# A change to a kernel

A Trainium2 kernel in raw Bass. Each change is traced through the code before it is run; then its result is given, and at the end why.

## The inputs

The reference program's inputs, by name, type and shape:

~~~text
x: float32 [128, 32, 256]
itok_B_1_198: int32 [128]
itok_Bx257_0_4111: int32 [128, 257]
itok_B_37_3939: int32 [128]
itok_B_0_7: int32 [128]
fside_8xS_0: float32 [8, 32]
L0_cond_weights: float32 [200, 32, 32]
L1_cond_Wq: float32 [256, 256]
L1_cond_Wk: float32 [128, 256]
L1_cond_Wv: float32 [128, 256]
L1_cond_Wo: float32 [256, 256]
L1_cond_q_norm_scale: float32 [32]
L1_cond_k_norm_scale: float32 [32]
L1_cond_k_blocks: float32 [4112, 4, 16, 32]
L1_cond_v_blocks: float32 [4112, 4, 16, 32]
L2_cond_weights: float32 [8, 32, 32]
L3_cond_weights: float32 [8, 32, 32]
~~~

## The kernel

This version passes the check below. Parts that the changes do not touch are left out, as marked.

~~~python
import math
from contextlib import ExitStack
import numpy as np
import concourse.bass as bass
from concourse import mybir
F32 = mybir.dt.float32
I32 = mybir.dt.int32
ALU = mybir.AluOpType
ACT = mybir.ActivationFunctionType
AX = mybir.AxisListType
P = 128
B, T, D = 128, 32, 256
H, G, HD = 8, 4, 32
GSZ = H // G
BLOCK, WINDOW = 16, 128
SUBJ = 8
EPS = 1e-6
TB = P // T
NT = B // TB
SPAN = WINDOW // BLOCK
NI = 3
SLOTS = SPAN + NI
JH = (SLOTS + 1) // 2
WS = 2 * JH
GB = 8
NG = B // GB
WP = GB * WS
WPX = (2 * GB - 1) * JH + 8
KEYS = WS * BLOCK
BE = G * BLOCK * HD
FAR = 1.0e6
MASKED = 2.0 ** 100
HEADS = H + G
QK = HEADS * HD
QKV = QK + G * HD
C_ID, C_BM, C_KAP, C_INV, C_IOTA, C_ITEM = 0, 128, 132, 132 + KEYS, 148 + KEYS, 148 + KEYS + 388
C_END = C_ITEM + NI
def constants():
    c = np.zeros((P, C_END), np.float32)
    p = np.arange(P)
    c[:, C_ID:C_ID + P] = np.eye(P)
    c[:, C_BM:C_BM + TB] = (p[:, None] // T == np.arange(TB))
    h, r, o, j = np.meshgrid(np.arange(2), np.arange(4), np.arange(4), np.arange(JH), indexing="ij")
    c[:, C_KAP:C_KAP + KEYS] = MASKED * ((JH * h + j) * BLOCK + 4 * o + r).reshape(-1)
    half = HD // 2
    c[:, C_INV:C_INV + half] = np.float32(1.0) / np.float32(10000.0) ** (np.arange(half, dtype=np.float32) / np.float32(half))
    c[:, C_IOTA:C_IOTA + 388] = np.arange(388)
    c[:, C_ITEM:C_ITEM + NI] = NI * p[:, None] + np.arange(NI)
    return c
def valid(index, count):
    return not isinstance(index, int) or 0 <= index < count
def wait(eng, sem, value):
    if not isinstance(value, int) or value > 0:
        eng.wait_ge(sem, value)
def wait_first(eng, sem, value, passed):
    wait(eng, sem, value)
    if not isinstance(value, int):
        eng.sem_inc(passed, 1)
def build(nc, x, conditions, tables, kv_lens, subjects, bias, w0, w2, w2t, w3, wqkv, wo, q_scale, k_scale,
          k_cache, v_cache, consts, out):
    NBLK = tables.shape[1]
    NCACHE = k_cache.shape[0]
    ctx = ExitStack()
    with ctx:
        def sb(name, shape, dt=F32):
            return ctx.enter_context(nc.sbuf_tensor(name, shape, dt))
        def sem(name):
            return ctx.enter_context(nc.semaphore(name))
        d_w = [nc.dram_tensor(f"d_w{k}", (B, T * T), F32).ap() for k in range(2)]
        d_w23 = nc.dram_tensor("d_w23", (SUBJ, T * T), F32).ap()
        d_item = nc.dram_tensor("d_item", (B, NI), F32).ap()
        d_m1 = nc.dram_tensor("d_m1", (P, P), F32).ap()
        d_m2 = nc.dram_tensor("d_m2", (P, P), F32).ap()
        d_win = nc.dram_tensor("d_win", (2, B, WS), F32).ap()
        new_rows = nc.dram_tensor("new_rows", (B * NI * BLOCK, 2 * G * HD), F32).ap()
        patched = [nc.dram_tensor(f"patched_{k}", (B * NI, BE), F32).ap() for k in "kv"]
        xall = sb("xall", [P, NT, D])
# ... lines 78 to 83 left out
        cst = sb("cst", [P, C_END])
# ... lines 85 to 95 left out
        arena = sb("arena", [P, 4, 2, BE])
# ... lines 97 to 103 left out
        inv = cst[:, C_INV:C_INV + HD // 2]
        def iota(n, first=0):
            return cst[:, C_IOTA + first:C_IOTA + first + n]
        WORK = 10240
        work = sb("work", [P, WORK])
        small = sb("small", [P, 512])
        smalli = sb("smalli", [P, 16], I32)
        at = [0]
        def cut(n):
            a = work[:, at[0]:at[0] + n]
            at[0] += n
            assert at[0] <= WORK, at[0]
            return a
        tabs = wc[1][:, :, :].rearrange("p n d -> p (n d)")
        tab_f, tab_i, pick = tabs[:, 0:NBLK], tabs[:, NBLK:2 * NBLK].bitcast(I32), tabs[:, 2 * NBLK:3 * NBLK]
        pre = arena[:, 3].rearrange("p a e -> p (a e)")
        pat = [0]
        def pcut(n):
            a = pre[:, pat[0]:pat[0] + n]
            pat[0] += n
            assert pat[0] <= 2 * BE, pat[0]
            return a
        zero_row = pcut(2 * G * HD)
        item_row = pcut(B * NI)
        same = pcut(NI * B * NI).rearrange("p (s i) -> p s i", s=NI)
        later_flat = pcut(NI * B * NI)
        later = later_flat.rearrange("p (s i) -> p s i", s=NI)
        spread = later_flat[:, 0:T * BLOCK]
        last_num = pcut(B * NI)
        ones = pcut(P)
        m1 = pcut(P)
        m2 = pcut(P)
        pack = pcut(32 + 32 + 64 + 64 + 2 * WS)
        p_tok, p_pos = pack[:, 0:32], pack[:, 32:64]
        p_up = pack[:, 64:128].rearrange("p (h t) -> p h t", h=GSZ)
        p_low = pack[:, 128:192].rearrange("p (h t) -> p h t", h=GSZ)
        p_win = pack[:, 192:192 + 2 * WS].rearrange("p (k j) -> p k j", k=2)
        biasg = pcut(T)
        ang, turn = sin[:, :, 1], cos[:, :, :]
        wbd = [cut(P) for _ in range(2)]
# ... lines 144 to 168 left out
        kv_i, f_i, s_i, sub_i, con_i = (smalli[:, k:k + 1] for k in range(5))
        blk_i = smalli[:, 8:8 + NI]
        kv_f, f_f, s_f, f32_f, low_f = (small[:, k:k + 1] for k in range(5))
        eps_c = small[:, 5:6]
        sidx = small[:, 8:8 + SLOTS]
        blk = small[:, 24:24 + SLOTS]
        rep = small[:, 40:40 + SLOTS]
        hit = small[:, 56:56 + SLOTS]
        base = small[:, 72:72 + NI]
        fmask = small[:, 80:96]
        cov = small[:, 96:144]
        wins = small[:, 144:192]
        keep = small[:, 192:240]
        cell = small[:, 240:288]
        ft = small[:, 288:320]
        tmp48 = small[:, 320:368]
        miss = small[:, 368:368 + SLOTS]
        ps = [ctx.enter_context(nc.psum_tensor(f"ps{k}", [P, 512], F32)) for k in range(8)]
        s_kv, s_tab, s_cs, s_idx, s_cst = sem("kv_loaded"), sem("tables_loaded"), sem("choices_loaded"), sem("items_stored"), sem("consts_loaded")
        s_x, s_wts, s_scl = sem("x_loaded"), sem("weights_loaded"), sem("scales_loaded")
        s_mixg = [sem(f"mix_gathered{k}") for k in range(2)]
        s_mixd = [sem(f"mix_stored{k}") for k in range(2)]
        s_mix = [sem(f"mix_loaded{k}") for k in range(2)]
        s_biasg = sem("biases_gathered")
        s_itemrow, s_blk, s_blki = sem("item_row_loaded"), sem("blocks_found"), sem("block_indices")
        s_itemg = sem("item_blocks_gathered")
        s_zero, s_zeroed, s_ones = sem("zero_row"), sem("new_rows_zeroed"), sem("ones_ready")
        s_pairs, s_cnt = sem("item_pairs"), sem("later_counts")
        s_counted = sem("counts_read")
        s_early, s_earlyd, s_m1 = sem("positions_ready"), sem("positions_stored"), sem("positions_loaded")
        s_pack, s_packd, s_m = sem("pack_ready"), sem("pack_stored"), sem("matrices_loaded")
        s_mz, s_mt, s_tidx = sem("matrix_cleared"), sem("matrices_transposed"), sem("indices_ready")
        s_trig, s_red = sem("angles_done"), sem("angles_reduced")
        s_dve = sem("vector_step")
        s_wsubj, s_w23p, s_w23s, s_w23d = sem("mixes_loaded_by_subject"), sem("mix_products"), sem("mixes_combined"), sem("combined_mixes_stored")
        s_gain, s_masked = sem("gain_ready"), sem("old_rows_masked")
# ... lines 205 to 228 left out
        xv = x.rearrange("(n b) c t -> (b c) n t", b=TB)
        outv = out.rearrange("(n b) c t -> n (b c) t", b=TB)
        mixv = [d.rearrange("(n b) (c d) -> (b c) n d", b=TB, c=T) for d in d_w]
        rowsv = new_rows.rearrange("(b s o) e -> s b o e", s=NI, o=BLOCK)
        patchedv = [d.rearrange("(b s) e -> s b e", s=NI) for d in patched]
        cachev = [c.rearrange("n g o d -> n (g o d)") for c in (k_cache, v_cache)]
        A_UN = 4
        NU = NG * GB
        block = ctx.enter_context(nc.Block())
        def store_item(sp, s):
            sp.wait_ge(s_addk, 2 * s + 2)
            sp.wait_ge(s_addv, 2 * s + 2)
            for k in range(2):
                sp.dma_start(patchedv[k][s], arena[:, s, k]).then_inc(s_patched, 16)
        def run_b(eng, slot):
            for i in (-1, 0):
                for c in range(16):
                    slot(i, c)
            with eng.Fori(1, NG // 2 - 1) as i:
                for c in range(16):
                    slot(i, c)
            for i in (NG // 2 - 1, NG // 2):
                for c in range(16):
                    slot(i, c)
        def ktr_rows(par, g, r):
            return arena[HD * g:HD * (g + 1), 3, par, 4 * WP * r:4 * WP * (r + 1)]
        def window_columns(bank):
            a = bank[:, 0:4 * WPX].rearrange("p (o m) -> p o m", o=4)
            lap = a[:, :, 0:8].unsqueeze(1).broadcast_to([P, 2 * GB, 4, 8])
            return bass.AP(tensor=lap.tensor, offset=lap.offset, ap=[lap.ap[0], [JH, 2 * GB], lap.ap[2], lap.ap[3]])
        @block.sync
        def _(sp):
            sp.dma_start(kv_i, kv_lens.unsqueeze(1)).then_inc(s_kv, 16)
            sp.dma_start(con_i, conditions.unsqueeze(1)).then_inc(s_cs, 16)
            sp.dma_start(sub_i, subjects.unsqueeze(1)).then_inc(s_cs, 16)
            sp.dma_start(tab_i, tables).then_inc(s_tab, 16)
            sp.wait_ge(s_early, 1)
            sp.dma_start(d_m1[0:32, :].rearrange("n (b t) -> (n b) t", b=TB), p_pos).then_inc(s_earlyd, 16)
            sp.dma_start(d_m1[32:96, :].rearrange("n (b t) -> (n b) t", b=2), pack[:, 64:128]).then_inc(s_earlyd, 16)
            sp.wait_ge(s_biasg, 16)
            sp.dma_start(d_m1[96:128, :].rearrange("n (b t) -> (n b) t", b=TB), biasg).then_inc(s_earlyd, 16)
            sp.wait_ge(s_mixg[0], 16)
            sp.dma_start(d_w[0], xmix[:, :]).then_inc(s_mixd[0], 16)
            sp.wait_ge(s_earlyd, 48)
            sp.dma_start(m1, d_m1).then_inc(s_m1, 16)
            sp.wait_ge(s_mixd[0], 16)
            sp.dma_start(wc[0][:, :, :], mixv[0]).then_inc(s_mix[0], 16)
            sp.wait_ge(s_blk, 1)
            sp.dma_start(d_item, blk[:, SPAN:SLOTS]).then_inc(s_idx, 16)
            sp.wait_ge(s_idx, 16)
            sp.dma_start(item_row, d_item.rearrange("b s -> (b s)").partition_broadcast(P)).then_inc(s_itemrow, 16)
            sp.wait_ge(s_pack, 1)
            sp.dma_start(d_m2[0:32, :].rearrange("n (b t) -> (n b) t", b=TB), p_tok).then_inc(s_packd, 16)
            sp.dma_start(d_m2[32:96, :].rearrange("n (b t) -> (n b) t", b=2), pack[:, 128:192]).then_inc(s_packd, 16)
            for k in range(2):
                sp.dma_start(d_win[k], p_win[:, k]).then_inc(s_packd, 16)
            sp.wait_ge(s_packd, 64)
            sp.wait_ge(s_mz, 1)
            sp.dma_start(m2[0:96, :], d_m2[0:96, :]).then_inc(s_m, 16)
            for k in range(2):
                sp.dma_start(m2[96 + NG * k:96 + NG * (k + 1), 0:WP],
                             d_win[k].rearrange("(n b) j -> n (b j)", b=GB)).then_inc(s_m, 16)
            sp.wait_ge(s_w23s, 2)
            sp.dma_start(d_w23.rearrange("s (c d) -> c s d", c=T), wsubj[:, 3]).then_inc(s_w23d, 16)
            sp.wait_ge(s_mixg[1], 16)
            sp.dma_start(d_w[1], xmix[:, :]).then_inc(s_mixd[1], 16)
            sp.wait_ge(s_mixd[1], 16)
            sp.dma_start(wc[1][:, :, :], mixv[1]).then_inc(s_mix[1], 16)
            for k in range(4):
                sp.wait_ge(s_scat[k], 16 * (NT // 4))
            for w in range(2 * NI):
                s, h = w // 2, w % 2
                if w >= 2:
                    sp.wait_ge(s_addk, w - 1)
                    sp.wait_ge(s_addv, w - 1)
                sp.dma_start(stage[:, w % 2], rowsv[s][:, 8 * h:8 * h + 8, :]).then_inc(s_stage[w % 2], 16)
                if w >= 3 and w % 2:
                    store_item(sp, (w - 3) // 2)
            store_item(sp, NI - 1)
# ... lines 308 to 324 left out
        def _(pool):
            pool.wait_ge(s_cs, 32)
            pool.indirect_dma_start(out=biasg, out_offset=None, in_=bias,
                                    in_offset=bass.IndirectOffsetOnAxis(ap=sub_i, axis=0),
                                    bounds_check=SUBJ - 1, oob_is_err=False).then_inc(s_biasg, 16)
            pool.indirect_dma_start(out=xmix[:, :], out_offset=None, in_=w0.rearrange("n c d -> n (c d)"),
                                    in_offset=bass.IndirectOffsetOnAxis(ap=con_i, axis=0),
                                    bounds_check=w0.shape[0] - 1, oob_is_err=False).then_inc(s_mixg[0], 16)
            pool.memset(m2, 0.0).then_inc(s_mz, 1)
            pool.memset(zero_row, 0.0).then_inc(s_zero, 1)
            pool.memset(ones, 1.0).then_inc(s_ones, 1)
            def expand(dst, src, sm):
                nc.gpsimd.tensor_tensor(dst.rearrange("p (b d) -> p b d", b=TB),
                                        src.unsqueeze(1).broadcast_to([P, TB, T]),
                                        bmask.unsqueeze(2).broadcast_to([P, TB, T]), ALU.mult).then_inc(sm, 1)
            def a_slot(i, c):
                k = A_UN * i + c - 4
                if valid(k, NT):
                    b = (c - 4) % 2
                    pool.wait_ge(s_qn, k + 1)
                    wait(pool, s_rb, k - 1)
                    wait(pool, s_ra, k - 1)
                    nc.gpsimd.tensor_tensor(qg[b], qn[b], gain[:, :, :].rearrange("p h d -> p (h d)"), ALU.mult).then_inc(s_qg, 1)
                k = A_UN * i + c + 1
                if valid(k, NT):
                    wait(pool, s_l0, k - 1)
                    expand(wbd[(c + 1) % 2], wc[0][:, k, :], s_wbd)
                k = A_UN * i + c - 5
                if valid(k, NT):
                    r = (c - 5) % 4
                    pool.wait_ge(s_qr, k + 1)
                    pool.wait_ge(s_v, k + 1)
                    if isinstance(k, int) and k == 0:
                        pool.wait_ge(s_w23d, 16)
                        pool.wait_ge(s_mixd[0], 16)
                        pool.indirect_dma_start(out=xmix[:, :], out_offset=None, in_=d_w23,
                                                in_offset=bass.IndirectOffsetOnAxis(ap=sub_i, axis=0),
                                                bounds_check=SUBJ - 1, oob_is_err=False).then_inc(s_mixg[1], 16)
                        pool.wait_ge(s_zeroed, 48)
                        pool.wait_ge(s_tidx, 1)
                    wait(pool, s_scat[r], 16 * (i + (c - 9) // 4 + 1))
                    nc.gpsimd.tensor_copy(rowi[:, r:r + 1], toki[:, bass.ds(k, 1)]).then_inc(s_ri, 1)
                    wait_first(pool, s_ri, k + 1, s_passed[0])
                    pool.indirect_dma_start(out=new_rows,
                                            out_offset=bass.IndirectOffsetOnAxis(ap=rowi[:, r:r + 1], axis=0),
                                            in_=qkvr[r][:, H * HD:QKV], in_offset=None,
                                            bounds_check=B * NI * BLOCK - 1, oob_is_err=False).then_inc(s_scat[r], 16)
            pool.wait_ge(s_mix[0], 16)
            pool.wait_ge(s_gain, 1)
            expand(wbd[0], wc[0][:, 0, :], s_wbd)
            pool.wait_ge(s_blki, 1)
            pool.wait_ge(s_itemrow, 16)
            for s in range(NI):
                for k in range(2):
                    pool.indirect_dma_start(out=arena[:, s, k], out_offset=None, in_=cachev[k],
                                            in_offset=bass.IndirectOffsetOnAxis(ap=blk_i[:, s:s + 1], axis=0),
                                            bounds_check=NCACHE - 1, oob_is_err=False).then_inc(s_itemg, 16)
            for n in range(3 * A_UN):
                a_slot(n // A_UN, n % A_UN)
            with pool.Fori(3, NT // A_UN - 1) as i:
                for c in range(A_UN):
                    a_slot(i, c)
            for n in range(NT - A_UN, NT + 6):
                a_slot(n // A_UN, n % A_UN)
            for w in range(2 * NI):
                s, h = w // 2, w % 2
                pool.wait_ge(s_stage[w % 2], 16 * (w // 2 + 1))
                pool.wait_ge(s_masked, 4 * NI)
                o = arena[:, s, 1].rearrange("p (g o d) -> p g o d", g=G, o=BLOCK)[:, :, 8 * h:8 * h + 8, :]
                nc.gpsimd.tensor_tensor(o, o, stage[:, w % 2, :, G * HD:2 * G * HD]
                                        .rearrange("p o (g d) -> p g o d", g=G), ALU.add).then_inc(s_addv, 1)
            def b_slot(i, c):
                if c % GB == 0:
                    g, par = 2 * i + c // GB + 2, (c // GB) % 2
                    if valid(g, NG):
# ... lines 400 to 402 left out
                        wait(pool, s_win[par], 32 * (i + 1))
                        nc.gpsimd.tensor_copy(blki[0:WP, par], wini[0:WP, :, bass.ds(g, 1)].rearrange("p k a -> p (k a)")).then_inc(s_bi, 1)
                        wait_first(pool, s_bi, g + 1, s_passed[0])
                        for k in range(2):
                            pool.indirect_dma_start(out=arena[0:WP, par, k], out_offset=None, in_=cachev[k],
                                                    in_offset=bass.IndirectOffsetOnAxis(ap=blki[0:WP, par, 0:1], axis=0),
                                                    bounds_check=NCACHE - 1, oob_is_err=False).then_inc(s_old[par], 16)
                if c % GB == 2:
                    g, par = 2 * i + c // GB + 2, (c // GB) % 2
                    if valid(g, NG):
                        wait_first(pool, s_old[par], 32 * (i + 2), s_passed[0])
                        for k in range(2):
                            pool.indirect_dma_start(out=arena[0:WP, par, k], out_offset=None, in_=patched[k],
                                                    in_offset=bass.IndirectOffsetOnAxis(ap=blki[0:WP, par, 1:2], axis=0),
                                                    bounds_check=B * NI - 1, oob_is_err=False).then_inc(s_win[par], 16)
                if c % GB == 1:
                    g, par = 2 * i + c // GB + 1, (c // GB + 1) % 2
                    if valid(g, NG):
                        wait(pool, s_s, G * (g - 1))
                        if isinstance(g, int) and g == 0:
                            pool.wait_ge(s_qtc, NT)
                        nc.gpsimd.tensor_copy(qs[par], qt[:, bass.ds(2 * g, 2)].rearrange("p n b h t -> p (n b h t)")).then_inc(s_qs, 1)
                if c % 4 == 0:
                    n, par = 4 * i + c // 4 - 1, (c // 4 - 1) % 2
                    if valid(n, NT):
                        wait(pool, s_l2, n - 1)
                        expand(wbd2[par], wc[1][:, bass.ds(n, 1), :].rearrange("p a d -> p (a d)"), s_w23)
            pool.wait_ge(s_qtc, NT)
            pool.wait_ge(s_mix[1], 16)
            for b in range(2):
                nc.gpsimd.memset(prob[b].rearrange("p g h k -> p (g h k)"), 0.0).then_inc(s_pz, 1)
            run_b(pool, b_slot)
        @block.vector
        def _(dve):
            v = nc.vector
            steps = [0]
            def link(ins):
                steps[0] += 1
                ins.then_inc(s_dve, 1)
                dve.wait_ge(s_dve, steps[0])
            dve.wait_ge(s_kv, 16)
            dve.wait_ge(s_cst, 16)
            v.tensor_scalar(f_i, kv_i, BLOCK - 1, None, ALU.bitwise_and)
            link(v.tensor_scalar(s_i, kv_i, int(math.log2(BLOCK)), None, ALU.arith_shift_right))
            v.tensor_copy(kv_f, kv_i)
            v.tensor_copy(f_f, f_i)
            link(v.tensor_copy(s_f, s_i))
            v.tensor_scalar(p_pos, iota(T), kv_f, None, ALU.add)
            v.tensor_scalar(ft, iota(T), f_f, None, ALU.add)
            v.tensor_scalar(low_f, s_f, float(-BLOCK), float(WINDOW - 1), ALU.mult, ALU.add)
            link(v.tensor_scalar(sidx, iota(SLOTS), s_f, float(-SPAN), ALU.add, ALU.add))
            for h in range(GSZ):
                v.tensor_scalar(p_up[:, h], ft, float(WINDOW), None, ALU.add)
                v.tensor_scalar(p_low[:, h], ft, low_f, None, ALU.max)
            link(v.tensor_scalar(sidx, sidx, 0.0, float(NBLK - 1), ALU.max, ALU.min))
            v.sem_inc(s_early, 1)
            dve.wait_ge(s_tab, 16)
            link(v.tensor_copy(tab_f, tab_i))
            for j in range(SLOTS):
                link(v.scalar_tensor_tensor(pick, iota(NBLK), sidx[:, j:j + 1], tab_f, ALU.is_equal, ALU.mult,
                                            accum_out=blk[:, j:j + 1]))
            link(v.tensor_copy(blk_i, blk[:, SPAN:SLOTS]))
            v.sem_inc(s_blk, 1)
            v.sem_inc(s_blki, 1)
            v.memset(eps_c, EPS)
            v.tensor_scalar(f32_f, f_f, float(T), None, ALU.add)
            link(v.tensor_scalar(tmp48, iota(NI * BLOCK), f_f, None, ALU.is_ge))
            v.scalar_tensor_tensor(cov, iota(NI * BLOCK), f32_f, tmp48, ALU.is_lt, ALU.mult)
            v.tensor_scalar(fmask, iota(BLOCK), f_f, None, ALU.is_equal)
            dve.wait_ge(s_scl, 32)
            v.tensor_scalar(gain[:, 0:H, :], scales[:, 0].unsqueeze(1).broadcast_to([P, H, HD]),
                            1.0, 256.0 ** -0.5, ALU.add, ALU.mult)
            link(v.tensor_scalar(gain[:, H:HEADS, :], scales[:, 1].unsqueeze(1).broadcast_to([P, G, HD]),
                                 1.0, None, ALU.add))
            v.sem_inc(s_gain, 1)
            dve.wait_ge(s_mt, 1)
            link(v.tensor_copy(t1[:, :], ps[3][:, 0:P]))
            link(v.tensor_tensor(ang, t1[:, 0:NT].unsqueeze(2).broadcast_to([P, NT, HD // 2]),
                                 inv.unsqueeze(1).broadcast_to([P, NT, HD // 2]), ALU.mult))
            magic = 1.5 * 2.0 ** 23
            c1 = 6.28125
            c2 = float(np.float32(math.floor((2 * math.pi - c1) * 2.0 ** 21) / 2.0 ** 21))
            c3 = float(np.float32(2 * math.pi - c1 - c2))
            link(v.tensor_scalar(turn, ang, 1.0 / (2 * math.pi), magic, ALU.mult, ALU.add))
            link(v.tensor_scalar(turn, turn, magic, None, ALU.subtract))
            for cc in (c1, c2, c3):
                link(v.scalar_tensor_tensor(ang, turn, -cc, ang, ALU.mult, ALU.add))
            lim = 3.1415925
            link(v.tensor_scalar(ang, ang, -lim, lim, ALU.max, ALU.min))
            link(v.scalar_tensor_tensor(turn, ang, -1.0, ang, ALU.mult, ALU.max))
            link(v.tensor_scalar(turn, turn, -1.0, math.pi / 2, ALU.mult, ALU.add))
            v.sem_inc(s_red, 1)
            dve.wait_ge(s_itemrow, 16)
            for s in range(NI):
                ins = v.tensor_scalar(same[:, s], item_row, blk[:, SPAN + s:SPAN + s + 1], None, ALU.is_equal)
            link(ins)
            for s in range(NI):
                ins = v.scalar_tensor_tensor(later[:, s], iota(B * NI), cst[:, C_ITEM + s:C_ITEM + s + 1], same[:, s],
                                             ALU.is_lt, ALU.mult)
            link(ins)
            v.sem_inc(s_pairs, 1)
            dve.wait_ge(s_w23p, 1)
            link(v.tensor_tensor(wsubj[:, 3].rearrange("c s d -> c (s d)"), ps[6][0:T, 0:SUBJ * T],
                                 wsubj[:, 0].rearrange("c s d -> c (s d)"), ALU.add))
            v.sem_inc(s_w23s, 1)
            link(v.tensor_tensor(wsubj[:, 3], wsubj[:, 3], wsubj[:, 2], ALU.add))
            v.sem_inc(s_w23s, 1)
            dve.wait_ge(s_cnt, 1)
            v.scalar_tensor_tensor(wins, ps[0][:, 0:48], 0.0, cov, ALU.is_equal, ALU.mult)
            v.tensor_scalar(keep, ps[1][:, 0:48], 0.0, None, ALU.is_equal)
            link(v.scalar_tensor_tensor(last_num, ps[2][:, 0:B * NI], 0.0, iota(B * NI, 1), ALU.is_equal, ALU.mult))
            v.sem_inc(s_counted, 1)
            for j in range(SLOTS):
                link(v.scalar_tensor_tensor(later_flat[:, 0:B * NI], item_row, blk[:, j:j + 1], last_num,
                                            ALU.is_equal, ALU.mult, accum_out=rep[:, j:j + 1]))
            v.memset(p_win.rearrange("p k j -> p (k j)"), FAR)
            v.tensor_scalar(hit, rep, 0.0, None, ALU.is_gt)
            v.tensor_scalar(base, rep[:, SPAN:SLOTS], float(BLOCK), -float(BLOCK) - FAR, ALU.mult, ALU.add)
            link(v.tensor_scalar(miss, rep, 0.0, None, ALU.is_equal))
            v.scalar_tensor_tensor(p_win[:, 0, 0:SLOTS], hit, FAR, blk, ALU.mult, ALU.add)
            for s in range(NI):
                v.scalar_tensor_tensor(cell[:, 16 * s:16 * s + 16], iota(BLOCK), base[:, s:s + 1],
                                       wins[:, 16 * s:16 * s + 16], ALU.add, ALU.mult)
            link(v.scalar_tensor_tensor(miss, miss, FAR, rep, ALU.mult, ALU.add))
            v.tensor_scalar(p_win[:, 1, 0:SLOTS], miss, -1.0, None, ALU.add)
            lap = cell[:, 0:T].unsqueeze(2).broadcast_to([P, T, BLOCK])
            lap = bass.AP(tensor=lap.tensor, offset=lap.offset, ap=[lap.ap[0], lap.ap[1], [1, BLOCK]])
            link(v.tensor_tensor(spread.rearrange("p (t f) -> p t f", f=BLOCK), lap,
                                 fmask.unsqueeze(1).broadcast_to([P, T, BLOCK]), ALU.mult))
            link(v.tensor_reduce(p_tok, spread.rearrange("p (t f) -> p t f", f=BLOCK), AX.X, ALU.add))
            link(v.tensor_scalar(p_tok, p_tok, FAR, None, ALU.add))
            v.sem_inc(s_pack, 1)
            def late_indices():
                dve.wait_ge(s_mt, 2)
                link(v.tensor_copy(t2[:, :], ps[7][:, 0:P]))
                v.tensor_copy(toki[:, :], t2[:, 0:NT])
                v.tensor_scalar(bounds[:, :, 0], t1[:, 32:96], MASKED, None, ALU.mult)
                v.tensor_copy(wini[:, :, :].rearrange("p k n -> p (k n)"), t2[:, 96:96 + 2 * NG])
                link(v.tensor_scalar(bounds[:, :, 1], t2[:, 32:96], 1.0, MASKED, ALU.add, ALU.mult))
                link(v.tensor_tensor(bounds[:, :, 2], bounds[:, :, 0], bounds[:, :, 1], ALU.subtract))
                v.sem_inc(s_tidx, 1)
            def mask_items(m):
                s, k, h = m // 4, (m // 2) % 2, m % 2
                if m == 0:
                    dve.wait_ge(s_itemg, 32 * NI)
                o = arena[:, s, k].rearrange("p (g o d) -> p g o d", g=G, o=BLOCK)[:, 2 * h:2 * h + 2]
                mask = keep[:, 16 * s:16 * s + 16].unsqueeze(1).broadcast_to([P, 2, BLOCK])
                v.tensor_tensor(o, o, mask.unsqueeze(3).broadcast_to([P, 2, BLOCK, HD]), ALU.mult).then_inc(s_masked, 1)
            def a_slot(i, c):
                k = A_UN * i + c
                if isinstance(k, int) and k == 3:
                    late_indices()
                if isinstance(k, int) and NT - 4 <= k < NT + 2:
                    mask_items(2 * (k - NT + 4))
                    mask_items(2 * (k - NT + 4) + 1)
                if valid(k, NT):
                    dve.wait_ge(s_l0, k + 1)
                    wait(dve, s_xt, k - 1)
                    wait(dve, s_xc, k - 1)
                    v.tensor_tensor(x1s[c % 2], psl[c % 2][:, 0:D], xall[:, k, :], ALU.add).then_inc(s_x1, 1)
                k = A_UN * i + c - 3
                b = (c - 3) % 2
                if valid(k, NT):
                    dve.wait_ge(s_sq, k + 1)
                    v.tensor_reduce(st[b][:, 0:HEADS], sq[b].rearrange("p (h d) -> p h d", d=HD), AX.X, ALU.add).then_inc(s_ss, 1)
                k = A_UN * i + c - 4
                b, r = (c - 4) % 2, (c - 4) % 4
                if valid(k, NT):
                    q4 = qg[b].rearrange("p (h e d) -> p h e d", e=2, d=HD // 2)
                    sw = bass.AP(tensor=q4.tensor, offset=q4[:, :, 1].offset, ap=[q4.ap[0], q4.ap[1], [-(HD // 2), 2], q4.ap[3]])
                    b4 = rb[b].rearrange("p (h e d) -> p h e d", e=2, d=HD // 2)
                    sn = sin[:, k].unsqueeze(1).broadcast_to([P, HEADS, 2, HD // 2])
                    cs = cos[:, k, :].unsqueeze(1).broadcast_to([P, 2 * HEADS, HD // 2])
                    dve.wait_ge(s_qg, k + 1)
                    if isinstance(k, int) and k == 0:
                        dve.wait_ge(s_trig, 3)
                    wait(dve, s_qr, k - 1)
                    v.tensor_tensor(b4, sw, sn, ALU.mult).then_inc(s_rb, 1)
                    v.tensor_tensor(ra[b].rearrange("p (h d) -> p h d", d=HD // 2), qg[b].rearrange("p (h d) -> p h d", d=HD // 2),
                                    cs, ALU.mult).then_inc(s_ra, 1)
                    dve.wait_ge(s_rb, k + 1)
                    dve.wait_ge(s_ra, k + 1)
                    wait(dve, s_scat[r], 16 * (i + (c - 8) // 4 + 1))
                    wait(dve, s_qt, k - 3)
                    v.tensor_tensor(qkvr[r][:, 0:QK], ra[b], rb[b], ALU.add).then_inc(s_qr, 1)
                k = A_UN * i + c - 3
                b = (c - 3) % 2
                if valid(k, NT):
                    dve.wait_ge(s_st, k + 1)
                    v.reciprocal(st[b][:, 2 * HEADS:3 * HEADS], st[b][:, HEADS:2 * HEADS]).then_inc(s_rc, 1)
                    dve.wait_ge(s_rc, k + 1)
                    wait(dve, s_qg, k - 1)
                    v.tensor_tensor(qn[b].rearrange("p (h d) -> p h d", d=HD),
                                    psq[b][:, 0:QK].rearrange("p (h d) -> p h d", d=HD),
                                    st[b][:, 2 * HEADS:3 * HEADS].unsqueeze(2).broadcast_to([P, HEADS, HD]),
                                    ALU.mult).then_inc(s_qn, 1)
            for n in range(3 * A_UN):
                a_slot(n // A_UN, n % A_UN)
# ... lines 601 to 612 left out
            def b_slot(i, c):
                U = 16 * i + c + 1
                b = (c + 1) % 2
                if valid(U, NU):
# ... lines 617 to 619 left out
                    for q in range(2):
                        v.tensor_tensor_reduce(smx[b][:, q], pss[(c + 1) % 4][:, KEYS * q:KEYS * (q + 1)],
                                               msk[((c + 1) // 4) % 2][:, KEYS * q:KEYS * (q + 1)], -1.0, MASKED * 256,
                                               ALU.add, ALU.min, accum_out=nmax[b][:, q:q + 1]).then_inc(s_sm, 1)
                w = c % GB
                g, par = 2 * i + c // GB + 1, (c // GB + 1) % 2
# ... lines 626 to 634 left out
                U = 16 * i + c
# ... lines 636 to 640 left out
                if c % 4 == 0:
                    n, b = 4 * i + c // 4 - 1, (c // 4 - 1) % 2
                    if valid(n, NT):
# ... lines 644 to 646 left out
                        for e in range(2):
                            r = slice(64 * e, 64 * e + 64)
                            v.tensor_tensor(on[b][r].rearrange("p (g d) -> p g d", g=2 * G),
                                            pso[r].rearrange("p (g e d) -> p g e d", g=2 * G, e=2)[:, :, e],
                                            rinv[b][r].unsqueeze(2).broadcast_to([64, 2 * G, HD]), ALU.mult).then_inc(s_on, 1)
                if c % 4 == 0:
                    n, b = 4 * i + (c - 8) // 4, ((c - 8) // 4) % 2
                    if valid(n, NT):
                        dve.wait_ge(s_l2, n + 1)
                        wait(dve, s_out[b], 16 * (2 * i + ((c - 8) // 4 - 2) // 2 + 1))
                        v.scalar_tensor_tensor(x4[b], psw[1], t1[:, bass.ds(96 + n, 1)], x2[b], ALU.add, ALU.add).then_inc(s_x4, 1)
                if c % 4 == 1:
                    n, par = 4 * i + c // 4 + 1, (c // 4 + 1) % 2
                    if valid(n, NT):
                        def bound(q, k):
                            return bounds[:, bass.ds(2 * n + q, 1), k:k + 1].rearrange("p a k -> p (a k)")
# ... lines 663 to 670 left out
                if c % 4 == 2:
                    n, b = 4 * i + (c - 6) // 4, ((c - 6) // 4) % 2
                    if valid(n, NT):
                        dve.wait_ge(s_wo, n + 1)
                        wait(dve, s_x4, n - 1)
                        wait(dve, s_l2, n - 1)
                        v.tensor_tensor(x2[b], psw[0], xall[:, bass.ds(n, 1), :].rearrange("p a d -> p (a d)"), ALU.add).then_inc(s_x2, 1)
            run_b(dve, b_slot)
        @block.scalar
        def _(act):
            a = nc.scalar
            act.dma_start(cst[:, :], consts).then_inc(s_cst, 16)
            act.dma_start(scales[:, 0], q_scale.partition_broadcast(P)).then_inc(s_scl, 16)
            act.dma_start(scales[:, 1], k_scale.partition_broadcast(P)).then_inc(s_scl, 16)
            for k, w in enumerate((w2, w2t, w3)):
                act.dma_start(wsubj[:, k], w.rearrange("s c d -> c s d")).then_inc(s_wsubj, 16)
            act.dma_start(xall[:, 0:NT // 4, :], xv[:, 0:NT // 4, :]).then_inc(s_x, 16)
            act.dma_start(wqkv_sb[:, :, :], wqkv).then_inc(s_wts, 16)
            act.dma_start(wo_sb[:, :, :], wo).then_inc(s_wts, 16)
            act.wait_ge(s_red, 1)
            a.activation(sin[:, :, 0], ang, ACT.Sin, scale=-1.0).then_inc(s_trig, 1)
            act.wait_ge(s_trig, 1)
            a.activation(sin[:, :, 1], ang, ACT.Sin).then_inc(s_trig, 1)
            a.activation(cos[:, :, :], turn, ACT.Sin).then_inc(s_trig, 1)
            act.wait_ge(s_itemrow, 16)
            act.dma_start(xall[:, NT // 4:NT, :], xv[:, NT // 4:NT, :]).then_inc(s_x, 16)
            act.wait_ge(s_zero, 1)
            for s in range(NI):
                act.dma_start(rowsv[s], zero_row.unsqueeze(1).broadcast_to([P, BLOCK, 2 * G * HD])).then_inc(s_zeroed, 16)
            def a_slot(i, c):
                k = A_UN * i + c
                if valid(k, NT):
                    act.wait_ge(s_x1, k + 1)
                    a.copy(xall[:, k, :], x1s[c % 2]).then_inc(s_xc, 1)
                k = A_UN * i + c - 1
                b = (c - 1) % 2
                if valid(k, NT):
                    act.wait_ge(s_xt, k + 1)
                    wait(act, s_qkv, k - 1)
                    a.copy(x1t[b], psx[b][:, 0:D].rearrange("p (c t) -> p c t", c=2)).then_inc(s_xtc, 1)
                k = A_UN * i + c - 3
                b = (c - 3) % 2
                if valid(k, NT):
                    act.wait_ge(s_ss, k + 1)
                    wait(act, s_rc, k - 1)
                    a.activation(st[b][:, HEADS:2 * HEADS], st[b][:, 0:HEADS], ACT.Sqrt, bias=eps_c, scale=1.0 / HD).then_inc(s_st, 1)
                k = A_UN * i + c - 2
                b, r = (c - 2) % 2, (c - 2) % 4
                if valid(k, NT):
                    act.wait_ge(s_qkv, k + 1)
                    wait(act, s_ss, k - 1)
                    a.activation(sq[b], psq[b][:, 0:QK], ACT.Square).then_inc(s_sq, 1)
                    wait(act, s_scat[r], 16 * (i + (c - 6) // 4 + 1))
                    a.copy(qkvr[r][:, QK:QKV], psq[b][:, QK:QKV]).then_inc(s_v, 1)
                k = A_UN * i + c - 5
                b = (c - 5) % 2
                if valid(k, NT):
                    act.wait_ge(s_qt, k + 1)
                    a.copy(qt[:, k].rearrange("p b h t -> p h b t"),
                           psqt[b][:, 0:GSZ * P].rearrange("p (h b t) -> p h b t", h=GSZ, b=TB)).then_inc(s_qtc, 1)
# ... lines 731 to 738 left out
            def b_slot(i, c):
# ... lines 740 to 747 left out
                U = 16 * i + c
# ... lines 749 to 753 left out
                U = 16 * i + c + 1
# ... lines 755 to 774 left out
        def _(pe):
            mm = nc.tensor.matmul
            pe.wait_ge(s_cst, 16)
            pe.wait_ge(s_m1, 16)
            nc.tensor.transpose(ps[3][:, 0:P], m1, ident).then_inc(s_mt, 1)
            pe.wait_ge(s_wsubj, 48)
            for s in range(SUBJ):
                last = mm(ps[6][0:T, T * s:T * (s + 1)], wsubj[:, 1, s], wsubj[:, 2, s], start=True, stop=True)
            last.then_inc(s_w23p, 1)
            pe.wait_ge(s_pairs, 1)
            for m, bank in ((later, ps[0]), (same, ps[1])):
                for s in range(NI):
                    for r in range(NI):
                        mm(bank[:, 16 * s:16 * s + 16], m[:, r].rearrange("p (b s) -> p s b", s=NI)[:, s],
                           cov[:, 16 * r:16 * r + 16], start=(r == 0), stop=(r == NI - 1))
            pe.wait_ge(s_ones, 1)
            for r in range(NI):
                last = mm(ps[2][:, 0:B * NI], ones, later[:, r], start=(r == 0), stop=(r == NI - 1))
            last.then_inc(s_cnt, 1)
            pe.wait_ge(s_wts, 32)
            pe.wait_ge(s_x, 32)
            pe.wait_ge(s_counted, 1)
            def a_slot(i, c):
                k = A_UN * i + c
                b = c % 2
                if isinstance(k, int) and k == 2:
                    pe.wait_ge(s_m, 48)
                    nc.tensor.transpose(ps[7][:, 0:P], m2, ident).then_inc(s_mt, 1)
                if valid(k, NT):
                    pe.wait_ge(s_wbd, k + 1)
                    wait(pe, s_x1, k - 1)
                    mm(psl[b][:, 0:D], wbd[b], xall[:, k, :], start=True, stop=True).then_inc(s_l0, 1)
                k = A_UN * i + c - 1
                b = (c - 1) % 2
                if valid(k, NT):
                    pe.wait_ge(s_x1, k + 1)
                    wait(pe, s_xtc, k - 1)
                    nc.tensor.transpose(psx[b][:, 0:P], x1s[b][:, 0:P], ident)
                    nc.tensor.transpose(psx[b][:, P:2 * P], x1s[b][:, P:2 * P], ident).then_inc(s_xt, 1)
                k = A_UN * i + c - 2
                b = (c - 2) % 2
                if valid(k, NT):
                    pe.wait_ge(s_xtc, k + 1)
                    wait(pe, s_qn, k - 1)
                    wait(pe, s_v, k - 1)
                    for d in range(2):
                        last = mm(psq[b][:, :], x1t[b][:, d], wqkv_sb[:, d, :], start=(d == 0), stop=(d == 1))
                    last.then_inc(s_qkv, 1)
                k = A_UN * i + c - 5
                b, r = (c - 5) % 2, (c - 5) % 4
                if valid(k, NT):
                    pe.wait_ge(s_qr, k + 1)
                    wait(pe, s_qtc, k - 1)
                    if isinstance(k, int) and k == 1:
                        pe.wait_ge(s_tidx, 1)
                    q = qkvr[r][:, 0:H * HD].rearrange("p (h e) -> p h e", h=GSZ)
                    for h in range(GSZ):
                        last = nc.tensor.transpose(psqt[b][:, P * h:P * (h + 1)], q[:, h], ident)
                    last.then_inc(s_qt, 1)
# ... lines 834 to 841 left out
            def keys_of(r, q, bb):
                return ktr[r:r + HD, q, 2 * bb:2 * bb + 2]
            def b_slot(i, c):
                if c % 2 == 0:
                    V = GB * i + c // 2 + 1
# ... lines 847 to 877 left out
                U = 16 * i + c
# ... lines 879 to 885 left out
                U = 16 * i + c - 1
# ... lines 887 to 922 left out
def kernel(**inputs):
# ... lines 924 to 940 left out
    args = [nc.dram_tensor(k, v.shape, _mybir.dt.from_np(v.dtype), kind="ExternalInput").ap() for k, v in arrays.items()]
    out = nc.dram_tensor("out", (B, T, D), F32, kind="ExternalOutput").ap()
# ... lines 943 to 946 left out
~~~

## The check

Each version is built for the chip and then run in the instruction-level simulator with its race detector on. The run must end, and the outputs must be finite and agree with the reference within bounds. A version can fail by a data race, a semaphore race, a deadlock, NaN or inf, wrong values, a read of memory that it has not written, or a refusal by the build. The simulator fills memory that was never written with NaN and refuses most reads of bytes that still belong to an earlier tile. The race detector takes semaphore waits and drains, with what follows from them, as order. Queue order serves between TensorE's matmuls and transposes, except in the row-tile case below; on another engine it does not order a compute instruction's write after an earlier compute instruction's read, whatever the distance. It also counts as data races, when nothing orders them, two engines on one PSUM bank and 32-partition quadrant, reads included; two matmuls from different row tiles of one tiling mode into one bank and quadrant; and two Pool instructions in which different Q7 cores both read or both write the same 16 partitions, the cores being counted from each operand's start partition. A wait on an engine's compute instruction covers its earlier compute instructions. Most reads of SBUF or PSUM bytes last written under another tensor's name are refused, padding included.

## Change 1, to the kernel above

~~~diff
--- before.py
+++ after.py
@@ -5,6 +5,7 @@
 from concourse import mybir
 F32 = mybir.dt.float32
 I32 = mybir.dt.int32
+BF16 = mybir.dt.bfloat16
 ALU = mybir.AluOpType
 ACT = mybir.ActivationFunctionType
 AX = mybir.AxisListType
@@ -125,12 +126,13 @@
             return a
         zero_row = pcut(2 * G * HD)
         item_row = pcut(B * NI)
-        same = pcut(NI * B * NI).rearrange("p (s i) -> p s i", s=NI)
-        later_flat = pcut(NI * B * NI)
-        later = later_flat.rearrange("p (s i) -> p s i", s=NI)
-        spread = later_flat[:, 0:T * BLOCK]
+        same = pcut(NI * B * NI // 2).bitcast(BF16).rearrange("p (s i) -> p s i", s=NI)
+        later = pcut(NI * B * NI // 2).bitcast(BF16).rearrange("p (s i) -> p s i", s=NI)
+        spread = pcut(T * BLOCK)
+        chosen = pcut(B * NI)
         last_num = pcut(B * NI)
-        ones = pcut(P)
+        ones = pcut(P // 2).bitcast(BF16)
+        cov = pcut(NI * BLOCK // 2).bitcast(BF16)
         m1 = pcut(P)
         m2 = pcut(P)
         pack = pcut(32 + 32 + 64 + 64 + 2 * WS)
@@ -176,7 +178,6 @@
         hit = small[:, 56:56 + SLOTS]
         base = small[:, 72:72 + NI]
         fmask = small[:, 80:96]
-        cov = small[:, 96:144]
         wins = small[:, 144:192]
         keep = small[:, 192:240]
         cell = small[:, 240:288]
@@ -185,7 +186,8 @@
         miss = small[:, 368:368 + SLOTS]
         ps = [ctx.enter_context(nc.psum_tensor(f"ps{k}", [P, 512], F32)) for k in range(8)]
         s_kv, s_tab, s_cs, s_idx, s_cst = sem("kv_loaded"), sem("tables_loaded"), sem("choices_loaded"), sem("items_stored"), sem("consts_loaded")
-        s_x, s_wts, s_scl = sem("x_loaded"), sem("weights_loaded"), sem("scales_loaded")
+        s_x = [sem(f"x_loaded{k}") for k in range(3)]
+        s_wts, s_scl = sem("weights_loaded"), sem("scales_loaded")
         s_mixg = [sem(f"mix_gathered{k}") for k in range(2)]
         s_mixd = [sem(f"mix_stored{k}") for k in range(2)]
         s_mix = [sem(f"mix_loaded{k}") for k in range(2)]
@@ -267,16 +269,16 @@
             sp.dma_start(d_m1[32:96, :].rearrange("n (b t) -> (n b) t", b=2), pack[:, 64:128]).then_inc(s_earlyd, 16)
             sp.wait_ge(s_biasg, 16)
             sp.dma_start(d_m1[96:128, :].rearrange("n (b t) -> (n b) t", b=TB), biasg).then_inc(s_earlyd, 16)
+            sp.wait_ge(s_blk, 1)
+            sp.dma_start(d_item, blk[:, SPAN:SLOTS]).then_inc(s_idx, 16)
+            sp.wait_ge(s_earlyd, 48)
+            sp.dma_start(m1, d_m1).then_inc(s_m1, 16)
+            sp.wait_ge(s_idx, 16)
+            sp.dma_start(item_row, d_item.rearrange("b s -> (b s)").partition_broadcast(P)).then_inc(s_itemrow, 16)
             sp.wait_ge(s_mixg[0], 16)
             sp.dma_start(d_w[0], xmix[:, :]).then_inc(s_mixd[0], 16)
-            sp.wait_ge(s_earlyd, 48)
-            sp.dma_start(m1, d_m1).then_inc(s_m1, 16)
             sp.wait_ge(s_mixd[0], 16)
             sp.dma_start(wc[0][:, :, :], mixv[0]).then_inc(s_mix[0], 16)
-            sp.wait_ge(s_blk, 1)
-            sp.dma_start(d_item, blk[:, SPAN:SLOTS]).then_inc(s_idx, 16)
-            sp.wait_ge(s_idx, 16)
-            sp.dma_start(item_row, d_item.rearrange("b s -> (b s)").partition_broadcast(P)).then_inc(s_itemrow, 16)
             sp.wait_ge(s_pack, 1)
             sp.dma_start(d_m2[0:32, :].rearrange("n (b t) -> (n b) t", b=TB), p_tok).then_inc(s_packd, 16)
             sp.dma_start(d_m2[32:96, :].rearrange("n (b t) -> (n b) t", b=2), pack[:, 128:192]).then_inc(s_packd, 16)
@@ -288,6 +290,7 @@
             for k in range(2):
                 sp.dma_start(m2[96 + NG * k:96 + NG * (k + 1), 0:WP],
                              d_win[k].rearrange("(n b) j -> n (b j)", b=GB)).then_inc(s_m, 16)
+            sp.dma_start(xall[:, NT // 2:NT, :], xv[:, NT // 2:NT, :]).then_inc(s_x[2], 16)
             sp.wait_ge(s_w23s, 2)
             sp.dma_start(d_w23.rearrange("s (c d) -> c s d", c=T), wsubj[:, 3]).then_inc(s_w23d, 16)
             sp.wait_ge(s_mixg[1], 16)
@@ -369,16 +372,15 @@
                                             out_offset=bass.IndirectOffsetOnAxis(ap=rowi[:, r:r + 1], axis=0),
                                             in_=qkvr[r][:, H * HD:QKV], in_offset=None,
                                             bounds_check=B * NI * BLOCK - 1, oob_is_err=False).then_inc(s_scat[r], 16)
+                    if isinstance(k, int) and 1 <= k <= 2 * NI:
+                        e, f = (k - 1) // 2, (k - 1) % 2
+                        pool.wait_ge(s_blki, 1)
+                        pool.indirect_dma_start(out=arena[:, e, f], out_offset=None, in_=cachev[f],
+                                                in_offset=bass.IndirectOffsetOnAxis(ap=blk_i[:, e:e + 1], axis=0),
+                                                bounds_check=NCACHE - 1, oob_is_err=False).then_inc(s_itemg, 16)
             pool.wait_ge(s_mix[0], 16)
             pool.wait_ge(s_gain, 1)
             expand(wbd[0], wc[0][:, 0, :], s_wbd)
-            pool.wait_ge(s_blki, 1)
-            pool.wait_ge(s_itemrow, 16)
-            for s in range(NI):
-                for k in range(2):
-                    pool.indirect_dma_start(out=arena[:, s, k], out_offset=None, in_=cachev[k],
-                                            in_offset=bass.IndirectOffsetOnAxis(ap=blk_i[:, s:s + 1], axis=0),
-                                            bounds_check=NCACHE - 1, oob_is_err=False).then_inc(s_itemg, 16)
             for n in range(3 * A_UN):
                 a_slot(n // A_UN, n % A_UN)
             with pool.Fori(3, NT // A_UN - 1) as i:
@@ -440,6 +442,10 @@
                 steps[0] += 1
                 ins.then_inc(s_dve, 1)
                 dve.wait_ge(s_dve, steps[0])
+            def lag(ins):
+                steps[0] += 1
+                ins.then_inc(s_dve, 1)
+                dve.wait_ge(s_dve, steps[0] - 1)
             dve.wait_ge(s_kv, 16)
             dve.wait_ge(s_cst, 16)
             v.tensor_scalar(f_i, kv_i, BLOCK - 1, None, ALU.bitwise_and)
@@ -459,8 +465,9 @@
             dve.wait_ge(s_tab, 16)
             link(v.tensor_copy(tab_f, tab_i))
             for j in range(SLOTS):
-                link(v.scalar_tensor_tensor(pick, iota(NBLK), sidx[:, j:j + 1], tab_f, ALU.is_equal, ALU.mult,
-                                            accum_out=blk[:, j:j + 1]))
+                lag(v.scalar_tensor_tensor((pick, chosen[:, 0:NBLK])[j % 2], iota(NBLK), sidx[:, j:j + 1], tab_f,
+                                           ALU.is_equal, ALU.mult, accum_out=blk[:, j:j + 1]))
+            dve.wait_ge(s_dve, steps[0])
             link(v.tensor_copy(blk_i, blk[:, SPAN:SLOTS]))
             v.sem_inc(s_blk, 1)
             v.sem_inc(s_blki, 1)
@@ -475,6 +482,15 @@
             link(v.tensor_scalar(gain[:, H:HEADS, :], scales[:, 1].unsqueeze(1).broadcast_to([P, G, HD]),
                                  1.0, None, ALU.add))
             v.sem_inc(s_gain, 1)
+            dve.wait_ge(s_itemrow, 16)
+            for s in range(NI):
+                ins = v.tensor_scalar(same[:, s], item_row, blk[:, SPAN + s:SPAN + s + 1], None, ALU.is_equal)
+            link(ins)
+            for s in range(NI):
+                ins = v.scalar_tensor_tensor(later[:, s], iota(B * NI), cst[:, C_ITEM + s:C_ITEM + s + 1], same[:, s],
+                                             ALU.is_lt, ALU.mult)
+            link(ins)
+            v.sem_inc(s_pairs, 1)
             dve.wait_ge(s_mt, 1)
             link(v.tensor_copy(t1[:, :], ps[3][:, 0:P]))
             link(v.tensor_tensor(ang, t1[:, 0:NT].unsqueeze(2).broadcast_to([P, NT, HD // 2]),
@@ -492,15 +508,6 @@
             link(v.scalar_tensor_tensor(turn, ang, -1.0, ang, ALU.mult, ALU.max))
             link(v.tensor_scalar(turn, turn, -1.0, math.pi / 2, ALU.mult, ALU.add))
             v.sem_inc(s_red, 1)
-            dve.wait_ge(s_itemrow, 16)
-            for s in range(NI):
-                ins = v.tensor_scalar(same[:, s], item_row, blk[:, SPAN + s:SPAN + s + 1], None, ALU.is_equal)
-            link(ins)
-            for s in range(NI):
-                ins = v.scalar_tensor_tensor(later[:, s], iota(B * NI), cst[:, C_ITEM + s:C_ITEM + s + 1], same[:, s],
-                                             ALU.is_lt, ALU.mult)
-            link(ins)
-            v.sem_inc(s_pairs, 1)
             dve.wait_ge(s_w23p, 1)
             link(v.tensor_tensor(wsubj[:, 3].rearrange("c s d -> c (s d)"), ps[6][0:T, 0:SUBJ * T],
                                  wsubj[:, 0].rearrange("c s d -> c (s d)"), ALU.add))
@@ -513,8 +520,9 @@
             link(v.scalar_tensor_tensor(last_num, ps[2][:, 0:B * NI], 0.0, iota(B * NI, 1), ALU.is_equal, ALU.mult))
             v.sem_inc(s_counted, 1)
             for j in range(SLOTS):
-                link(v.scalar_tensor_tensor(later_flat[:, 0:B * NI], item_row, blk[:, j:j + 1], last_num,
-                                            ALU.is_equal, ALU.mult, accum_out=rep[:, j:j + 1]))
+                lag(v.scalar_tensor_tensor((chosen, spread[:, 0:B * NI])[j % 2], item_row, blk[:, j:j + 1], last_num,
+                                           ALU.is_equal, ALU.mult, accum_out=rep[:, j:j + 1]))
+            dve.wait_ge(s_dve, steps[0])
             v.memset(p_win.rearrange("p k j -> p (k j)"), FAR)
             v.tensor_scalar(hit, rep, 0.0, None, ALU.is_gt)
             v.tensor_scalar(base, rep[:, SPAN:SLOTS], float(BLOCK), -float(BLOCK) - FAR, ALU.mult, ALU.add)
@@ -684,19 +692,20 @@
             act.dma_start(scales[:, 1], k_scale.partition_broadcast(P)).then_inc(s_scl, 16)
             for k, w in enumerate((w2, w2t, w3)):
                 act.dma_start(wsubj[:, k], w.rearrange("s c d -> c s d")).then_inc(s_wsubj, 16)
-            act.dma_start(xall[:, 0:NT // 4, :], xv[:, 0:NT // 4, :]).then_inc(s_x, 16)
+            act.dma_start(xall[:, 0:NT // 4, :], xv[:, 0:NT // 4, :]).then_inc(s_x[0], 16)
             act.dma_start(wqkv_sb[:, :, :], wqkv).then_inc(s_wts, 16)
             act.dma_start(wo_sb[:, :, :], wo).then_inc(s_wts, 16)
+            act.wait_ge(s_itemrow, 16)
+            act.wait_ge(s_mix[0], 16)
+            act.wait_ge(s_zero, 1)
+            for s in range(NI):
+                act.dma_start(rowsv[s], zero_row.unsqueeze(1).broadcast_to([P, BLOCK, 2 * G * HD])).then_inc(s_zeroed, 16)
+            act.dma_start(xall[:, NT // 4:NT // 2, :], xv[:, NT // 4:NT // 2, :]).then_inc(s_x[1], 16)
             act.wait_ge(s_red, 1)
             a.activation(sin[:, :, 0], ang, ACT.Sin, scale=-1.0).then_inc(s_trig, 1)
             act.wait_ge(s_trig, 1)
             a.activation(sin[:, :, 1], ang, ACT.Sin).then_inc(s_trig, 1)
             a.activation(cos[:, :, :], turn, ACT.Sin).then_inc(s_trig, 1)
-            act.wait_ge(s_itemrow, 16)
-            act.dma_start(xall[:, NT // 4:NT, :], xv[:, NT // 4:NT, :]).then_inc(s_x, 16)
-            act.wait_ge(s_zero, 1)
-            for s in range(NI):
-                act.dma_start(rowsv[s], zero_row.unsqueeze(1).broadcast_to([P, BLOCK, 2 * G * HD])).then_inc(s_zeroed, 16)
             def a_slot(i, c):
                 k = A_UN * i + c
                 if valid(k, NT):
@@ -792,7 +801,7 @@
                 last = mm(ps[2][:, 0:B * NI], ones, later[:, r], start=(r == 0), stop=(r == NI - 1))
             last.then_inc(s_cnt, 1)
             pe.wait_ge(s_wts, 32)
-            pe.wait_ge(s_x, 32)
+            pe.wait_ge(s_x[0], 16)
             pe.wait_ge(s_counted, 1)
             def a_slot(i, c):
                 k = A_UN * i + c
@@ -800,6 +809,9 @@
                 if isinstance(k, int) and k == 2:
                     pe.wait_ge(s_m, 48)
                     nc.tensor.transpose(ps[7][:, 0:P], m2, ident).then_inc(s_mt, 1)
+                if isinstance(k, int) and k == NT // 4:
+                    pe.wait_ge(s_x[1], 16)
+                    pe.wait_ge(s_x[2], 16)
                 if valid(k, NT):
                     pe.wait_ge(s_wbd, k + 1)
                     wait(pe, s_x1, k - 1)
~~~

### Trace

1. The diff in order.
 - `BF16` is new.
 - `same`, `later`, `ones` and `cov` become bf16 cuts of arena slot 3. `spread` and `chosen` get their own cuts. `cov` leaves `small`.
 - `s_x` becomes three semaphores.
 - SP stores and loads the item row and `m1` before the mix round trip, and later loads `xall[:, 16:32]`.
 - Pool moves six item gathers into `a_slot` at k = 1..6.
 - DVE gains `lag`, used in the two SLOTS loops. The `same`/`later` block moves ahead of the `s_mt` wait.
 - ACT issues the new_rows zeroing and `xall[:, 8:16]` before the `s_red` wait.
 - PE waits `s_x[0]` at first, and `s_x[1]` and `s_x[2]` at k = 8.

2. Space in `pre`. The limit is 2*BE = 4096 words. SLOTS = 11, JH = 6, WS = 12. The cuts are 256 + 384 + 576 + 576 + 512 + 384 + 384 + 64 + 24 + 128 + 128 + 216 + 32 = 3664 words, or 14656 bytes of 16384. The old layout took 3960. The assert holds. The tables take 3*NBLK words of `wc[1]`, which holds 32*32 = 1024 per partition by the view `mixv`, so NBLK is at most 341 and `chosen[:, 0:NBLK]` fits in 384.

3. Can bf16 lose values? `same`, `later`, `cov` and `ones` hold only 0 or 1: `ALU.is_equal`, `is_lt` and `is_ge` results and their products, and for `ones` a memset of 1.0. The matmuls pair `later` or `same` with `cov`, and `ones` with `later`, so both operands are bf16 each time. PSUM accumulates in fp32, so the counts are exact. `last_num`, `chosen` and `spread`, which carry numbers up to 384 or FAR, stay fp32. No value changes.

4. Are the bf16 operands legal? The stationary view takes 128 columns at step 3, starting at element offset 384*r + s. A 2-byte start satisfies the element alignment rule. The moving `later[:, r]` has 384 columns, under 512. DVE writes these into SBUF, not PSUM, so the 4-byte PSUM write rule does not apply. The read for `wins` has one PSUM input and one SBUF input. The accumulating instructions have fp32 outputs. The halved cuts are contiguous with unit last step, so the bitcasts give 1152, 1152, 128 and 48 elements.

5. First `lag` loop. Let s0 be the count after `link(v.tensor_copy(tab_f, tab_i))`. Trip j = 0 writes `pick`, increments to s0+1 and waits s0, already met. Trip 1 writes `chosen`, then waits s0+1, so trip 0 has completed. Trip 2 writes `pick` again, ordered after trip 0. A middle trip 5 writes `chosen` after trip 3, since the wait after trip 4 was s0+4. The last trip 10 leaves one instruction open, and `dve.wait_ge(s_dve, steps[0])` closes it before `blk_i` reads columns 8 to 10. The `accum_out` columns are distinct. `sidx` was linked earlier.

6. Could two open increments on `s_dve` meet the wait in the wrong order? All come from VectorE, whose queue the Trainium skill's PSUM page calls strict FIFO, and the check says that a wait on an engine's compute instruction covers its earlier compute instructions. The wait for s0+j therefore names trip j-1. The increment of trip j can only come after it.

7. Second `lag` loop: even trips write `chosen`, odd trips `spread[:, 0:384]`, again with two trips between writes. `last_num` is linked before. `later` is no longer overwritten here. The closing wait precedes `hit`, `base` and `miss`, which read `rep`. The later full write of `spread` follows that wait and two links.

8. Moved `same`/`later` block. `same` reads `item_row` after `s_itemrow` 16; its three instructions are linked before `later` reads them, and `later` is linked before `s_pairs`. Is `cov` visible to PE at `s_pairs`? It is written before the two `gain` instructions, the second linked, so its completion is covered. `tmp48` was linked before `cov` read it. `ones` is covered by `s_ones`.

9. PSUM with the earlier start: PE can now write banks 0, 1 and 2 while DVE copies `ps[3]` into `t1`. The banks differ. PE's `a_slot` still waits `s_counted`, which follows DVE's reads of `ps[3]`, `ps[6]` and banks 0 to 2, so no reuse starts earlier than those reads.

10. Circular waits? SP needs `s_early`, `s_biasg` and `s_blk`, which depend on loads and on Pool's first gathers. Then come `s_m1` and `s_itemrow`, then `s_mix[0]` from `s_mixg[0]`. ACT's new waits on `s_itemrow`, `s_mix[0]` and `s_zero` need nothing that ACT issues afterwards: cst, scales and wsubj are already started. DVE passes `s_itemrow`, releases `s_pairs`, then waits `s_mt`, whose transpose PE issues first after `s_m1`. DVE then gives `s_red`, and ACT runs the sines. No cycle appears.

11. Item gathers. Pool's prologue runs n = 0..11 with k = n - 5, so k is the int 1..6 for n = 6..11. (e, f) runs (0,0), (0,1), (1,0), (1,1), (2,0), (2,1): six gathers, 96 increments, matching `32 * NI` at `mask_items(0)`, k = 28. The runtime loop has k non-int, and the last trips have k from 23 up, so none repeats. `blk_i` is guarded by `s_blki`, and slots 0 to 2 do not touch `pre`. The removed `s_itemrow` wait guarded no operand of these gathers. Any other early user of slots 0 to 2 would be met later than before, not sooner.

12. `xall`. k = 0..7 reads the first quarter behind `s_x[0]` 16. At k = 8, inside a static prologue if PE's driver matches the others (that line is left out), PE waits for both remaining parts, covering columns 8..15 and 16..31. DVE reads `xall[:, k]` after `s_l0` k+1, and ACT overwrites it after `s_x1`, so both inherit PE's wait. Each part has its own semaphore. SP's load follows `s_pack` and `s_mz`, and PE's k = 2 already needs SP's matrices, so the k = 8 wait adds no cycle.

13. Zeroing: ACT reads `zero_row` after `s_zero`; Pool's first scatter still waits `s_zeroed` 48 before touching new_rows. `d_item` is stored with `s_idx` 16 awaited before its broadcast, and `m1` follows `s_earlyd` 48. The reordered SP lines keep each store-to-load wait.

14. Weighing: no certain or possible fault was found. The riskiest new access is the alternating `pick`/`chosen` write with one instruction open, closed by `dve.wait_ge(s_dve, steps[0] - 1)` and the full wait after each loop. The residual doubt lies in left-out users of the changed names and in the bitcast views. The forecast is a pass.

Verdict before the run: it passes the check (chance of passing: 86 in 100).

### Result

The version passed the check.

## Why change 1 passed

A near version failed with a data race:

~~~text
RaceCondition: Single-core race (core 0)
WRITE(wc1) without proper synchronization with prior op WRITE(wc1) which is DVE instruction #16, but this WRITE is only synchronized with DVE instructions through #15.
[cut]
~~~

From that version to this one:

~~~diff
--- before.py
+++ after.py
@@ -443,4 +443,8 @@
                 ins.then_inc(s_dve, 1)
                 dve.wait_ge(s_dve, steps[0])
+            def lag(ins):
+                steps[0] += 1
+                ins.then_inc(s_dve, 1)
+                dve.wait_ge(s_dve, steps[0] - 1)
             dve.wait_ge(s_kv, 16)
             dve.wait_ge(s_cst, 16)
@@ -462,7 +466,7 @@
             link(v.tensor_copy(tab_f, tab_i))
             for j in range(SLOTS):
-                ins = v.scalar_tensor_tensor(pick, iota(NBLK), sidx[:, j:j + 1], tab_f, ALU.is_equal, ALU.mult,
-                                             accum_out=blk[:, j:j + 1])
-            link(ins)
+                lag(v.scalar_tensor_tensor((pick, chosen[:, 0:NBLK])[j % 2], iota(NBLK), sidx[:, j:j + 1], tab_f,
+                                           ALU.is_equal, ALU.mult, accum_out=blk[:, j:j + 1]))
+            dve.wait_ge(s_dve, steps[0])
             link(v.tensor_copy(blk_i, blk[:, SPAN:SLOTS]))
             v.sem_inc(s_blk, 1)
@@ -517,7 +521,7 @@
             v.sem_inc(s_counted, 1)
             for j in range(SLOTS):
-                ins = v.scalar_tensor_tensor(chosen, item_row, blk[:, j:j + 1], last_num,
-                                             ALU.is_equal, ALU.mult, accum_out=rep[:, j:j + 1])
-            link(ins)
+                lag(v.scalar_tensor_tensor((chosen, spread[:, 0:B * NI])[j % 2], item_row, blk[:, j:j + 1], last_num,
+                                           ALU.is_equal, ALU.mult, accum_out=rep[:, j:j + 1]))
+            dve.wait_ge(s_dve, steps[0])
             v.memset(p_win.rearrange("p k j -> p (k j)"), FAR)
             v.tensor_scalar(hit, rep, 0.0, None, ALU.is_gt)
~~~

The easiest place to break is the pair of SLOTS loops on DVE, where the change drops a full `link` after each trip. In the near version all eleven trips of the first loop wrote `pick`, which lies in `wc[1]`, and only the last was linked. Its message is a write of wc1 against DVE instruction #16, synchronized only through #15. Counting the printed DVE compute instructions from 1, the copy into `tab_f` is #15 and trip 0 is #16, so the blamed pair is likely trips 0 and 1.

In this version `(pick, chosen[:, 0:NBLK])[j % 2]` gives neighbouring trips different buffers. `dve.wait_ge(s_dve, steps[0] - 1)` after trip j covers trip j-1, so trip j+1 may reuse that buffer. Trip 2 rewrites `pick` only after trip 0 is covered. `dve.wait_ge(s_dve, steps[0])` closes the last trip before `blk_i` reads `blk`.

The second loop uses the same scheme with `chosen` and `spread`. The near version rewrote `chosen` there without waits; the printed message does not reach that loop. The new cuts `spread` and `chosen` keep these writes off `later`.

The deciding rule comes from the message and the check: off TensorE, overlapping writes by two compute instructions of one engine need a semaphore wait or a drain between them in this checker.

The trace in hindsight. The forecast was right. Step 5 decided it, with steps 6 and 7: one open trip, two alternating buffers, a full wait after each loop. The cuts recount to 3664 words of 4096, the gathers to six and 96 increments, and the `lag` counts hold. Two side remarks are wrong, without effect on the verdict: step 3 bounds `chosen` by 384 or FAR, though in the first loop it also holds table values, and step 7 says two trips lie between writes to one buffer, where the writes are two trips apart with one trip between. Step 2 inferred the shape of `wc[1]` from `mixv`; step 11 left other early users of slots 0 to 2 unseen; step 12 rested on PE's left-out driver. The pass settles, for this check, the doubts about left-out users and the bf16 bitcast views. How a chip orders these overlapping DVE writes was not run.

To carry over. When a wait after every same-engine instruction is relaxed to trail by one, check that neighbouring trips write different buffers, that the wait covers the trip which last used the buffer, and that a full wait stands before the results are read.
